# A change to a kernel

A Trainium2 kernel in raw Bass. Each change is traced through the code before it is run; then its result is given, and at the end why.

## The kernel

This version passes the check below. Parts that the changes do not touch are left out, as marked.

~~~python
import concourse.bass as bass
from concourse import mybir
from contextlib import ExitStack
F32 = mybir.dt.float32
F32R = mybir.dt.float32r
BF16 = mybir.dt.bfloat16
I32 = mybir.dt.int32
ALU = mybir.AluOpType
ACT = mybir.ActivationFunctionType
AX = mybir.AxisListType
P = 128
BATCH, T, D = 4, 512, 256
E, F = 8, 256
H = 16
HD = D // H
KT = D // P
FT = F // P
NT = BATCH * T // P
QT = T // P
EPS = 1e-5
# ... lines 21 to 24 left out
RSQRT_SEED = float(0x5F3759DF)
CB = E * FT
NBLOCK = 2 * BATCH
NCH = NBLOCK * CB
LAG = 2
NG, NA = 3, 3
NHID, NHT = 3, 2
NWB, NWD, NSTAGE, NST = 2, 2, 3, 3
GH = 4
GR = H // GH
HT = T // 2
HM = P // HD
Q_PARTS = (0, 0, 0, 1, 1, 2)
K_PARTS = (0, 1, 2, 0, 1, 0)
KROWS = len(Q_PARTS) * HD
SROWS = KROWS + 2
LAYOUT = [[(0, 0, 0)], [(1, 0, 0)], [(0, 1, 0), (0, 3, 384)], [(1, 1, 0), (1, 3, 384)],
          [(0, 2, 0), (1, 2, 256)]]
WHERE = {(h, j): (k, c) for k, row in enumerate(LAYOUT) for h, j, c in row}
# ... lines 44 to 52 stand in the diff
    def __init__(self, eng, sem):
        self.eng, self.sem, self.count = eng, sem, 0
    def __call__(self, ins):
        self.count += 1
        ins.then_inc(self.sem, 1)
        self.eng.wait_ge(self.sem, self.count)
M0, PERIOD = 27.1, 4.55
def schedule():
    at = []
    def put(t, *items):
        at.extend((t, it) for it in items)
    for n in range(NCH):
# ... lines 65 to 72 left out
        put(n + 0.85, ("hi", n))
        put(n + 1.35, ("lo", n))
    for q in range(NBLOCK):
# ... lines 76 to 110 stand in the diff
        put(max(2 * m - 1.7, wt_at[m // E] + 0.35), ("wb", m))
        if m >= E:
            put(2 * m + 0.1, ("wdl", m))
# ... lines 114 to 121 stand in the diff
            put(head + 2.3 * f, ("x", b, f))
            for u in range(4):
                put(head + 2.3 * f + 0.5 + 0.4 * u, ("qk", b, f, u))
# ... lines 125 to 149 left out
        for before, it in zip(uses, uses[NA:]):
# ... lines 151 to 156 left out
                break
    return [(x, it) for it, x in t.items()]
# ... lines 159 to 165 stand in the diff
}
def order_of(at, engine):
# ... lines 168 to 175 stand in the diff
            return ctx.enter_context(nc.sbuf_tensor(name, shape, dt))
        def sem(name):
            return ctx.enter_context(nc.semaphore(name))
# ... lines 179 to 181 left out
            return nc.dram_tensor(name, shape, dt, kind="Internal").ap()
        at = schedule()
# ... lines 184 to 189 stand in the diff
                if it[2] in latest:
                    XN_BEFORE[it] = latest[it[2]]
                latest[it[2]] = ("xt" if it[0] == "ln" else "x",) + it[1:]
        x_res = sb("x_res", [P, NT, D])
# ... lines 194 to 196 left out
        wa = sb("wa", [P, 4, KT, 2 * D], F32R)
        wr = sb("wr", [P, KT, 2 * E], F32R)
        temp = sb("temp", [P, 1])
# ... lines 200 to 208 stand in the diff
        stats = sb("stats", [P, NT, 6])
        mv = sb("mv", [P, NT, 2])
# ... lines 211 to 217 stand in the diff
        hid = [sb(f"hid{i}", [P, T]) for i in range(NHID)]
        ht_hi = [sb(f"ht_hi{i}", [P, T], F32R) for i in range(NHT)]
        ht_lo = [sb(f"ht_lo{i}", [P, T], F32R) for i in range(NHT)]
        wb = [sb(f"wb{i}", [P, T]) for i in range(NWB)]
        wt = sb("wt", [QT * E, P])
# ... lines 223 to 225 left out
        zone = sb("zone", [P, QT, E])
        ndist = sb("ndist", [P, QT, E])
        near = sb("near", [P, 2, QT, E])
# ... lines 229 to 235 left out
        k_st = sb("k_st", [P, NST, GH, T], BF16)
# ... lines 237 to 239 left out
        junk = sb("junk", [P, NA, T], BF16)
        mx = [sb(f"mx{i}", [P, GH * QT]) for i in range(2)]
# ... lines 242 to 247 stand in the diff
        x2_lo = sb("x2_lo", [P, KT, T], F32R)
        parts = [sb(f"parts{i}", [P, 3, HT], BF16) for i in range(2)]
        rest = sb("rest", [P, HT])
        def over(name, shape, dt, at):
            return nc.alloc_sbuf_tensor_at(name, shape, dt, offset=at)
        ct_hi = [over(f"ct_hi{i}", [P, KT, HT], F32R, x2_at + 2048 * i) for i in range(2)]
# ... lines 254 to 262 stand in the diff
        wts_dram = dram("wts_rows", (NBLOCK, E, QT, P), F32)
        wd_dram = dram("wd_parts", (E, P, FT * 2 * D), F32)
        qk_dram = dram("qk_parts", (BATCH, 2 * KT, 3, P, T), BF16)
        x_in = [sem(f"x_in{b}") for b in range(BATCH)]
        small_in = sem("small_in")
        stage_in = [sem(f"stage_in{i}") for i in range(NSTAGE)]
        consts = sem("consts")
# ... lines 270 to 273 left out
        a_hi = sem("a_hi")
# ... lines 275 to 281 stand in the diff
        gu_full = sem("gu_full")
        gu_free = sem("gu_free")
        tanh_done = sem("tanh_done")
        hw_done = sem("hw_done")
# ... lines 286 to 291 stand in the diff
        st_done = sem("st_done")
# ... lines 293 to 296 left out
        te_done = sem("te_done")
# ... lines 298 to 304 stand in the diff
        qk_m = sem("qk_m")
        qk_l = sem("qk_l")
        qk_st = [sem(f"qk_st{i}") for i in range(2)]
        st_ld = [sem(f"st_ld{i}") for i in range(NST)]
# ... lines 309 to 313 left out
        out_sem = sem("out_sem")
        def full(it):
            return USE[it] + 1
        def rbank(it):
            return ra[USE[it] % NA]
        def emptied(it):
            return ra_free[USE[it] % NA], USE[it] // NA + 1
        def loads_of(n, ring, first):
            return sum(1 for k in range(first, n + 1) if k % ring == n % ring)
        with nc.Block() as block:
            @block.tensor
            def _(pe):
# ... lines 326 to 329 left out
                for it in PE_ORDER:
# ... lines 331 to 354 left out
                    if kind == "d":
# ... lines 356 to 365 left out
                        w_hi, w_lo = wd[m % NWD][:, f, 0:D], wd[m % NWD][:, f, D:2 * D]
                        b_ = dn[i // 2][:, i % 2 * D:(i % 2 + 1) * D]
                        h_hi, h_lo = (h[n % NHT][:, i * P:(i + 1) * P] for h in (ht_hi, ht_lo))
                        mm(b_, h_hi, w_hi, start=k == 0 and i % 2 == 0, stop=False, skip_group_check=True)
                        mm(b_, h_hi, w_lo, start=False, stop=False, skip_group_check=True)
# ... lines 371 to 376 stand in the diff
                            pe.wait_ge(ln_done, 2 * (2 * it[1] + m + 1))
                        else:
                            pe.wait_ge(aln_done, 2 * (2 * it[1] + m + 1))
                        for i in range(2):
                            for c in range(KT):
                                last = transpose(o[:, (2 * c + i) * P:(2 * c + i + 1) * P],
# ... lines 383 to 398 left out
                    if kind == "qk":
# ... lines 400 to 404 left out
                        for c in range(KT):
                            w_hi, w_lo = (wa[:, w, c, s * D + m * P:s * D + (m + 1) * P] for s in range(2))
                            mm(o[:, 0:HT], w_hi, x2_hi[:, c, tok], start=c == 0, stop=False)
                            mm(o[:, 0:HT], w_hi, x2_lo[:, c, tok], start=False, stop=False)
                            last = mm(o[:, 0:HT], w_lo, x2_hi[:, c, tok], start=False, stop=c == KT - 1)
                        last.then_inc(ra_full, 1)
                    if kind in ("v", "wo"):
                        w = 2 if kind == "v" else 3
# ... lines 413 to 428 stand in the diff
                        G, hh, i = b * GR + g, s // QT, s % QT
                        if s == 0:
                            pe.wait_ge(st_ld[G % NST], 32 * len(Q_PARTS) * (G // NST + 1))
                        mm(o[:, 0:(i + 1) * P], q_st[0:KROWS, G % NST, hh, i * P:(i + 1) * P],
                           k_st[0:KROWS, G % NST, hh, 0:(i + 1) * P], start=True, stop=True).then_inc(ra_full, 1)
                    if kind == "mt":
                        G = it[1] * GR + it[2]
                        pe.wait_ge(*emptied(("max", it[1], it[2], GH * QT - 1)))
                        transpose(o[0:GH * QT, 0:P], mx[G % 2][:, :]).then_inc(ra_full, 1)
                    if kind == "exp":
# ... lines 439 to 445 stand in the diff
                            hh = 2 * pr + hp
                            last = mm(o[:, c:c + T - j * P], k_st[0:SROWS, G % NST, hh, j * P:(j + 1) * P],
                                      q_st[0:SROWS, G % NST, hh, j * P:T], start=True, stop=True)
                        last.then_inc(ra_full, 1)
                    if kind == "pv":
                        b, g = it[1:]
                        G = b * GR + g
# ... lines 453 to 466 left out
                    if kind == "t2":
                        b, p = it[1:]
                        pe.wait_ge(*emptied(("t1", b, GR - 1)))
                        for i in range(2):
                            for c in range(KT):
                                last = transpose(o[:, (2 * c + i) * P:(2 * c + i + 1) * P],
                                                 cn[:, 2 * p + i, c * P:(c + 1) * P])
                        last.then_inc(ra_full, 1)
            @block.scalar
            def _(act):
                act.dma_start(stage_r[:, :, :], A["Wr"].rearrange("(k p) e -> p k e", p=P)).then_inc(small_in, 16)
# ... lines 478 to 484 stand in the diff
                for it in ACT_ORDER:
                    kind = it[0]
                    if kind in RING:
                        o, freed = rbank(it), ra_free[USE[it] % NA]
# ... lines 489 to 499 stand in the diff
                        nc.scalar.activation(wgu_hi[:, e, :, :], stage[e % NSTAGE][:, :, 0:2 * F],
                                             ACT.Copy).then_inc(g_hi, 1)
# ... lines 502 to 508 left out
                    if kind == "sa":
# ... lines 510 to 512 left out
                        for w in range(2):
                            ins = nc.scalar.activation(wa[:, 2 * k + w, :, 0:D], stage[i][:, :, w * D:(w + 1) * D],
                                                       ACT.Copy)
# ... lines 516 to 525 stand in the diff
                            ins = normalise(xn[m][:, i, :], b * QT + 2 * m + i)
                            ins.then_inc(ln_done if kind == "ln" else aln_done, 1)
                    if kind == "xt":
                        q, m = it[1:]
                        nc.scalar.activation(xt_hi[q % 2][:, :, m * HT:(m + 1) * HT],
                                             o[:, :].rearrange("p (c t) -> p c t", c=KT),
# ... lines 532 to 538 stand in the diff
                        nc.scalar.activation(near[:, 0, :, :], ndist[:, :, :], ACT.Exp, scale=1.0 / 0.1)
                        nc.scalar.activation(near[:, 1, :, :], ndist[:, :, :], ACT.Exp, scale=1.0 / 0.3).then_inc(te_done, 1)
                    if kind == "wt":
                        q = it[1]
# ... lines 543 to 548 stand in the diff
                        if n >= NHID:
                            act.wait_ge(lo_done, n - NHID + 1)
                        nc.scalar.activation(hid[n % NHID][:, :], gu[2 * n % NG][:, :], ACT.Tanh,
                                             scale=0.5).then_inc(tanh_done, 1)
# ... lines 553 to 564 left out
                    if kind == "qk":
                        b, f, u = it[1:]
                        k, bias = b * 8 + f * 4 + u, (bq, bk)[u % 2]
                        if k >= 2:
                            act.wait_ge(qk_st[k % 2], 16 * (k // 2))
                        nc.scalar.activation(parts[k % 2][:, 0, :], o[:, 0:HT], ACT.Identity,
                                             bias=bias[:, u // 2:u // 2 + 1]).then_inc(qk_h, 1)
                    if kind == "ql":
                        b, f, u = it[1:]
                        k = b * 8 + f * 4 + u
                        act.wait_ge(*emptied(("qk", b, f, u)))
# ... lines 576 to 582 stand in the diff
                                                   o[:, :].rearrange("p (i h c) -> p i h c", i=2, c=HD), ACT.Copy)
                        ins.then_inc(freed, 1)
                    if kind == "mt":
                        G = it[1] * GR + it[2]
# ... lines 587 to 589 left out
                    if kind == "mx":
                        G = it[1] * GR + it[2]
# ... lines 592 to 609 left out
                    if kind == "t2":
# ... lines 611 to 613 left out
                        nc.scalar.activation(ct_hi[p][:, :, :], o[:, :].rearrange("p (c t) -> p c t", c=KT),
                                             ACT.Copy).then_inc(chi_done, 1)
            @block.vector
            def _(dve):
                link = Chain(dve, own)
# ... lines 619 to 647 stand in the diff
                    link(nc.vector.tensor_tensor(eq[a3], eq[a3], rev[a3], ALU.mult))
                    link(nc.vector.tensor_reduce(out=top[:, :], in_=eq[a3], axis=AX.X, op=ALU.max))
                def route_piece(q, k):
                    if k == 0:
# ... lines 652 to 654 left out
                        nc.vector.scalar_tensor_tensor(out=ndist[a3], in0=inh[a3], scalar=-1.0, in1=inh[a3],
                                                       op0=ALU.mult, op1=ALU.min).then_inc(nd_done, 1)
                        link(nc.vector.scalar_tensor_tensor(out=zone[a3], in0=th[a3], scalar=2.0 * LOWER - 1.0, in1=zone[a3],
# ... lines 658 to 681 stand in the diff
                            dve.wait_ge(ra_full, full(("wt", q - 1)))
                        nc.vector.scalar_tensor_tensor(out=wts[:, :, :].rearrange("p e i -> p i e"), in0=zone[a3],
                                                       scalar=0.25, in1=wide(sums[:, 3, :]), op0=ALU.mult,
                                                       op1=ALU.mult).then_inc(wts_done, 1)
                for it in DVE_ORDER:
                    kind = it[0]
                    if kind in RING:
                        o, freed = rbank(it), ra_free[USE[it] % NA]
                    if kind == "small":
# ... lines 691 to 702 stand in the diff
                        nc.vector.tensor_tensor(wgu_lo[:, e, :, :], stage[e % NSTAGE][:, :, 0:2 * F],
# ... lines 704 to 709 left out
                    if kind == "sa":
# ... lines 711 to 713 left out
                        for w in range(2):
# ... lines 715 to 733 stand in the diff
                        dve.wait_ge(xhi_done, 2 * q + m + 1)
                        nc.vector.tensor_tensor(xt_lo[q % 2][:, :, half], o[:, :].rearrange("p (c t) -> p c t", c=KT),
                                                f32(xt_hi[q % 2][:, :, half]), ALU.subtract).then_inc(freed, 1)
# ... lines 737 to 748 left out
                    if kind == "h":
# ... lines 750 to 753 left out
                        nc.vector.tensor_tensor(tb, tb, gu[(2 * n + 1) % NG][:, :], ALU.mult).then_inc(gu_free, 1)
# ... lines 755 to 762 stand in the diff
                        b, f = it[1:]
                        dve.wait_ge(x2hi_done, 2 * b + f + 1)
                        half = slice(f * HT, (f + 1) * HT)
                        nc.vector.tensor_tensor(x2_lo[:, :, half], o[:, :].rearrange("p (c t) -> p c t", c=KT),
                                                f32(x2_hi[:, :, half]), ALU.subtract).then_inc(freed, 1)
                    if kind == "qk":
                        b, f, u = it[1:]
                        k, bias = b * 8 + f * 4 + u, (bq, bk)[u % 2]
# ... lines 771 to 782 left out
                    if kind == "max":
# ... lines 784 to 790 stand in the diff
                                                       accum_out=mx[(b * GR + g) % 2][:, s:s + 1]).then_inc(freed, 1)
                    if kind == "mt":
                        dve.wait_ge(mh_done, it[1] * GR + it[2] + 1)
                        nc.vector.tensor_tensor(mp[:, 1, :], o[0:GH * QT, 0:P], mp[:, 0, :], ALU.subtract).then_inc(freed, 1)
# ... lines 795 to 804 left out
                    if kind == "t2":
                        dve.wait_ge(chi_done, 2 * it[1] + it[2] + 1)
                        nc.vector.tensor_tensor(ct_lo[it[2]][:, :, :], o[:, :].rearrange("p (c t) -> p c t", c=KT),
                                                f32(ct_hi[it[2]][:, :, :]), ALU.subtract).then_inc(freed, 1)
# ... lines 809 to 814 stand in the diff
            def _(pool):
                chain = Chain(pool, consts)
# ... lines 817 to 838 stand in the diff
                        tb = hid[n % NHID][:, :]
                        pool.wait_ge(gu_free, 2 * n + 2)
                        pool.wait_ge(wb_ld[m % NWB], 16 * (m // NWB + 1))
# ... lines 842 to 854 left out
            def _(sp):
                for it in SP_ORDER:
# ... lines 857 to 884 left out
                    if kind == "wdl":
                        m = it[1]
                        e = m % E
                        sp.wait_ge(wd_st[e % NWD], 16 * (e // NWD + 1))
                        if m - NWD < E:
                            sp.wait_ge(wd_st[(m - NWD) % NWD], 16 * ((m - NWD) // NWD + 1))
# ... lines 891 to 905 stand in the diff
                        b, f, u = it[1:]
                        k = b * 8 + f * 4 + u
                        sp.wait_ge(qk_l, k + 1)
                        sp.dma_start(qk_dram[b, u, :, :, f * HT:(f + 1) * HT].rearrange("c p t -> p c t"),
                                     parts[k % 2][:, :, :]).then_inc(qk_st[k % 2], 16)
                    if kind == "st":
# ... lines 912 to 918 left out
                        for w, (stack, parts_of) in enumerate(((q_st, Q_PARTS), (k_st, K_PARTS))):
                            for j, part in enumerate(parts_of):
                                sp.dma_start(stack[j * HD:(j + 1) * HD, G % NST, :, :],
                                             qk_dram[b, 2 * m + w, part][heads, :].rearrange("(h f) t -> f h t", f=HD)
                                             ).then_inc(st_ld[G % NST], 16)
# ... lines 924 to 933 stand in the diff
    from concourse.bass_utils import run_bass_kernel_spmd
    def raw(name):
        return np.asarray(inputs["L0_" + name])
    def row(name):
        return np.ascontiguousarray(np.broadcast_to(raw(name)[None, :], (P, raw(name).shape[0])))
    arrays = {
# ... lines 940 to 946 left out
        "WkT": np.ascontiguousarray(raw("attn_Wk").T),
        "WvT": np.ascontiguousarray(raw("attn_Wv").T),
# ... lines 949 to 955 stand in the diff
         for n, a in arrays.items()}
    out = nc.dram_tensor("out_x", (BATCH * T, D), F32, kind="ExternalOutput").ap()
# ... lines 958 to 960 left out
~~~

## The check

Each version is built for the chip and then run in the instruction-level simulator with its race detector on. The run must end, and the outputs must be finite and agree with the reference within bounds. A version can fail by a data race, a semaphore race, a deadlock, NaN or inf, wrong values, a read of memory that it has not written, or a refusal by the build. The simulator fills memory that was never written with NaN and refuses most reads of bytes that still belong to an earlier tile. The race detector takes semaphore waits and drains, with what follows from them, as order. Queue order serves between TensorE's matmuls and transposes, except in the row-tile case below; on another engine it does not order a compute instruction's write after an earlier compute instruction's read, whatever the distance. It also counts as data races, when nothing orders them, two engines on one PSUM bank and 32-partition quadrant, reads included; two matmuls from different row tiles of one tiling mode into one bank and quadrant; and two Pool instructions in which different Q7 cores both read or both write the same 16 partitions, the cores being counted from each operand's start partition. A wait on an engine's compute instruction covers its earlier compute instructions. Most reads of SBUF or PSUM bytes last written under another tensor's name are refused, padding included.

## Change 1, to the kernel above

~~~diff
--- before.py
+++ after.py
@@ -44,9 +44,10 @@
 PB = len(LAYOUT)
 GB = 2 * PB
 MASKS = 3
-CONSTS = 9
-ROUTE_PIECES = 5
-RSTD_PIECES = 4
+CONSTS = 7
+ROUTE_PIECES = 8
+NEWTON = 3
+STATS_OF = [(0, 1), (1, BATCH)] + 2 * [(b, b + 1) for b in range(BATCH)]
 def f32(ap):
     return ap.bitcast(F32)
 class Chain:
@@ -76,35 +77,49 @@
         put(CB * (q + 1) + LAG - 1 + 0.95, ("add", q))
     for e in range(E):
         put(2 * e - 7.5 if e else -20, ("ld", e))
-        put(2 * e - 3.0 if e else -8.6, ("sg", e))
+        put(2 * e - 3.0 if e else -9.45, ("sg", e))
         put(2 * e + 0.05 if e >= NWD else 2 * e - 2.02, ("sd", e))
         put(2 * e + 0.2, ("wds", e))
     for k in range(2):
         put(2 * (E + k) - 5.5, ("la", k))
         put(2 * (E + k) - 1.0, ("sa", k))
-    for b, t in enumerate((-21, -6.0, -1.0, 3.0)):
+    for b, t in enumerate((-21, -6.0, 0.9, 1.8)):
         put(t, ("ldx", b))
     wt_at = {0: 1.0}
-    put(-9.4, ("small",))
+    put(-9.35, ("small",))
+    put(17.8, ("bias",))
     put(-9.3, ("ln", 0, 0), ("ln", 0, 1))
     put(-9.2, ("xt", 0, 0), ("xt", 0, 1))
     put(-8.3, ("z", 0))
     put(1.0, ("wt", 0))
-    for k in range(RSTD_PIECES):
-        put(-9.5, ("rstd", 0, k))
+    put(-9.52, ("stats", 0, 0))
+    put(-9.51, ("stats", 0, 1))
+    put(-9.5, ("var", 0))
+    put(-9.49, ("newton", 0, 0))
+    put(-9.48, ("newton", 0, 1))
+    for j in range(6):
+        put(3.6 + 0.2 * j, ("stats", 1, j))
+    put(4.9, ("var", 1))
+    put(5.1, ("newton", 1, 0))
+    put(5.4, ("newton", 1, 1))
     for k in range(ROUTE_PIECES):
-        put(-7.9 + 0.1 * k, ("route", 0, k))
+        put(-7.9 + 0.05 * k, ("route", 0, k))
     for q in range(1, NBLOCK):
         start = CB * (q - 1) + {4: 2.2, 6: 6.8, 7: 8.2}.get(q, 5.0)
-        for k in range(RSTD_PIECES):
-            put(start + 0.25 * k, ("rstd", q, k))
+        if q >= BATCH:
+            s = q - BATCH + 2
+            put(start, ("stats", s, 0))
+            put(start + 0.2, ("stats", s, 1))
+            put(start + 0.4, ("var", s))
+            put(start + 0.6, ("newton", s, 0))
+            put(start + 0.85, ("newton", s, 1))
         put(start + 1.2, ("ln", q, 0))
         put(start + 1.4, ("ln", q, 1))
         put(start + 2.0, ("xt", q, 0))
         put(start + 2.4, ("xt", q, 1))
         put(start + 3.0, ("z", q))
         for k in range(ROUTE_PIECES):
-            put(start + 3.75 + 0.35 * k, ("route", q, k))
+            put(start + 3.75 + 0.23 * k, ("route", q, k))
         wt_at[q] = start + 5.8
         put(wt_at[q], ("wt", q))
     for m in range(NBLOCK * E):
@@ -114,8 +129,14 @@
     for b in range(BATCH):
         meet = [M0 + PERIOD * (b * GR + g) for g in range(GR + 1)]
         head = meet[0] - (9.8 if b else 7.65)
-        for k in range(RSTD_PIECES):
-            put(head - 1.4 + 0.25 * k, ("arstd", b, k))
+        s = BATCH + 2 + b
+        put(head - 1.4, ("stats", s, 0))
+        put(head - 1.2, ("stats", s, 1))
+        put(head - 1.1, ("var", s))
+        put(head - 0.95, ("newton", s, 0))
+        put(head - 0.7, ("newton", s, 1))
+        for m in range(2):
+            put(head + 3.0 + 2.0 * m, ("xb", b, m))
         put(head - 0.4, ("aln", b, 0))
         put(head - 0.2, ("aln", b, 1))
         for f in range(2):
@@ -159,7 +180,7 @@
 DELAY = {
     "act": {"t": 0.19, "hi": 0.34, "xt": 0.12, "x": 0.12, "route": -0.25, "wt": 0.08, "qk": 0.14, "ql": 0.16, "v": 0.45,
             "max": 0.0, "mt": 0.08, "exp": 0.06, "pv": 0.48, "t2": 0.12},
-    "dve": {"t": 0.32, "h": 0.19, "add": 0.07, "xt": 0.25, "x": 0.25, "z": 0.38, "qk": 0.26, "ql": 0.26, "max": 0.05,
+    "dve": {"bias": 0.2, "t": 0.32, "h": 0.19, "add": 0.07, "xt": 0.25, "x": 0.25, "z": 0.38, "qk": 0.26, "ql": 0.26, "max": 0.05,
             "mt": 0.2, "t1": 0.12, "t2": 0.24, "wo": 0.4},
     "pool": {"exp": 0.2},
     "sp": {"wt": 0.2, "ql": 0.4, "add": 0.3},
@@ -168,8 +189,8 @@
     late = DELAY.get(engine, {})
     return [it for _, it in sorted(((t + late.get(it[0], 0.0), it) for t, it in at), key=lambda x: x[0])]
 LAST = {k: "act" for k in ("wt", "v", "exp", "pv")} | {
-    k: "dve" for k in ("xt", "x", "z", "qk", "max", "mt", "t1", "t2", "wo")}
-RING = ("xt", "z", "wt", "x", "qk", "v", "max", "mt", "exp", "pv", "t1", "t2", "wo")
+    k: "dve" for k in ("bias", "xt", "x", "z", "qk", "max", "mt", "t1", "t2", "wo")}
+RING = ("bias", "xt", "z", "wt", "x", "qk", "v", "max", "mt", "exp", "pv", "t1", "t2", "wo")
 def build(nc, A, out):
     with ExitStack() as ctx:
         def sb(name, shape, dt=F32):
@@ -184,6 +205,10 @@
         PE_ORDER, ACT_ORDER, DVE_ORDER, POOL_ORDER, SP_ORDER = (
             order_of(at, e) for e in ("pe", "act", "dve", "pool", "sp"))
         USE = {it: k for k, it in enumerate(it for it in PE_ORDER if it[0] in RING)}
+        ends = [it[1] for it in POOL_ORDER if it[0] == "newton" and it[2] == 1]
+        STATS_DONE = {("ln", q): ends.index(min(q, 1) if q < BATCH else q - BATCH + 2) + 1 for q in range(NBLOCK)}
+        STATS_DONE |= {("aln", b): ends.index(BATCH + 2 + b) + 1 for b in range(BATCH)}
+        VAR_DONE = {it[1]: k + 1 for k, it in enumerate(it for it in DVE_ORDER if it[0] == "var")}
         XN_BEFORE, latest = {}, {}
         for it in ACT_ORDER:
             if it[0] in ("ln", "aln"):
@@ -200,9 +225,8 @@
         half_rt = sb("half_rt", [P, 1])
         bq = sb("bq", [P, KT])
         bk = sb("bk", [P, KT])
-        rows = sb("rows", [2, 2, D], F32R)
-        ones = sb("ones", [2, P], F32R)
-        sel = sb("sel", [2, 1])
+        bv = sb("bv", [P, KT])
+        bias_all = sb("bias_all", [P, D])
         ident = sb("ident", [P, P])
         rev = sb("rev", [P, QT, E])
         mask = sb("mask", [P, T], BF16)
@@ -211,7 +235,7 @@
         var = sb("var", [P, NT])
         rstd = sb("rstd", [P, NT])
         shift = sb("shift", [P, NT])
-        ntmp = sb("ntmp", [P, QT])
+        ntmp = sb("ntmp", [P, NT])
         xn = [sb(f"xn{i}", [P, 2, D]) for i in range(2)]
         xt_hi = [sb(f"xt_hi{i}", [P, KT, T], F32R) for i in range(2)]
         xt_lo = [sb(f"xt_lo{i}", [P, KT, T], F32R) for i in range(2)]
@@ -242,6 +266,7 @@
         mp = sb("mp", [GH * QT, 2, P], BF16)
         cx = sb("cx", [P, T])
         rec = sb("rec", [P, QT * GH])
+        cn_at = nc.sbuf_base
         cn = sb("cn", [P, QT, D])
         x2_at = nc.sbuf_base
         x2_hi = sb("x2_hi", [P, KT, T], F32R)
@@ -254,9 +279,9 @@
         ct_lo = [over(f"ct_lo{i}", [P, KT, HT], F32R, x2_at + 4096 + 2048 * i) for i in range(2)]
         stage = [over(f"stage{i}", [P, KT, 3 * D], F32, probs_at + 6144 * i) for i in range(NSTAGE)]
         stage_r = over("stage_r", [P, KT, E], F32, x2_at + 5120)
-        rows_in = over("rows_in", [2, 2, D], F32, x2_at)
-        rows_hi = over("rows_hi", [2, 2, D], F32R, x2_at + 2048)
-        ones_f = over("ones_f", [2, P], F32, x2_at + 4096)
+        bv_hi = over("bv_hi", [P, KT, P], F32R, cn_at)
+        bv_lo = over("bv_lo", [P, KT, P], F32R, cn_at + 1024)
+        minus = over("minus", [96, 2 * NST * GH * T // 96], BF16, x2_at)
         gu = [bank(f"gu{i}") for i in range(NG)]
         dn = [bank(f"dn{i}") for i in range(2)]
         ra = [bank(f"ra{i}") for i in range(NA)]
@@ -275,7 +300,13 @@
         a_lo = sem("a_lo")
         r_hi = sem("r_hi")
         r_lo = sem("r_lo")
-        rows_done = sem("rows_done")
+        rt_done = sem("rt_done")
+        minus_in = sem("minus_in")
+        bv_done = sem("bv_done")
+        bias_done = sem("bias_done")
+        var_done = sem("var_done")
+        newton = sem("newton")
+        xb_done = sem("xb_done")
         wd_st = [sem(f"wd_st{i}") for i in range(NWD)]
         wd_ld = [sem(f"wd_ld{i}") for i in range(NWD)]
         wb_ld = [sem(f"wb_ld{i}") for i in range(NWB)]
@@ -286,6 +317,7 @@
         hi_done = sem("hi_done")
         lo_done = sem("lo_done")
         down_done = sem("down_done")
+        half_done = sem("half_done")
         x_done = sem("x_done")
         ra_full = sem("ra_full")
         ra_free = [sem(f"ra_free{i}") for i in range(NA)]
@@ -298,7 +330,6 @@
         wts_done = sem("wts_done")
         w_st = sem("w_st")
         own = sem("own")
-        ast_done = sem("ast_done")
         aln_done = sem("aln_done")
         x2hi_done = sem("x2hi_done")
         qk_h = sem("qk_h")
@@ -371,6 +402,8 @@
                         last = mm(b_, h_lo, w_hi, start=False, stop=k == CB - 1, skip_group_check=True)
                         if i == QT - 1:
                             last.then_inc(down_done, 1)
+                        if k == CB - 1 and i == 1:
+                            last.then_inc(half_done, 1)
                     if kind in ("xt", "x"):
                         m = it[2]
                         if kind == "xt":
@@ -413,16 +446,23 @@
                         hi, lo = (x2_hi, x2_lo) if kind == "v" else (ct_hi[it[2]], ct_lo[it[2]])
                         if kind == "wo":
                             pe.wait_ge(*emptied(("t2",) + it[1:]))
-                        pe.wait_ge(rows_done, 2)
                         for i in range(2):
                             first = it[2] * HT if kind == "v" else 0
                             b_, tok = o[:, i * D:(i + 1) * D], slice(first + i * P, first + (i + 1) * P)
-                            mm(b_, ones[:, :], rows[:, w - 2, :], start=True, stop=False)
                             for c in range(KT):
                                 w_hi, w_lo = wa[:, w, c, 0:D], wa[:, w, c, D:2 * D]
-                                mm(b_, hi[:, c, tok], w_hi, start=False, stop=False)
+                                mm(b_, hi[:, c, tok], w_hi, start=c == 0, stop=False)
                                 mm(b_, hi[:, c, tok], w_lo, start=False, stop=False)
                                 last = mm(b_, lo[:, c, tok], w_hi, start=False, stop=c == KT - 1)
+                        last.then_inc(ra_full, 1)
+                    if kind == "bias":
+                        pe.wait_ge(bv_done, 2)
+                        pe.wait_ge(a_lo, 2)
+                        for c in range(KT):
+                            w_hi, w_lo = wa[:, 3, c, 0:D], wa[:, 3, c, D:2 * D]
+                            mm(o[:, 0:D], bv_hi[:, c, :], w_hi, start=c == 0, stop=False)
+                            mm(o[:, 0:D], bv_hi[:, c, :], w_lo, start=False, stop=False)
+                            last = mm(o[:, 0:D], bv_lo[:, c, :], w_hi, start=False, stop=c == KT - 1)
                         last.then_inc(ra_full, 1)
                     if kind == "max":
                         b, g, s = it[1:]
@@ -439,7 +479,7 @@
                         b, g, r = it[1:]
                         G, pr = b * GR + g, r // PB
                         if r == 0 and G == 0:
-                            pe.wait_ge(consts, CONSTS)
+                            pe.wait_ge(minus_in, 32)
                         if r == 0:
                             pe.wait_ge(mx_ld[G % NST], 32 * (G // NST + 1))
                         for hp, j, c in LAYOUT[r % PB]:
@@ -478,7 +518,8 @@
                 act.dma_start(temp[:, :], A["temp"]).then_inc(small_in, 16)
                 act.dma_start(bq[:, :], A["bq"]).then_inc(small_in, 16)
                 act.dma_start(bk[:, :], A["bk"]).then_inc(small_in, 16)
-                act.dma_start(rows_in[:, :, :], A["rows"]).then_inc(small_in, 16)
+                act.dma_start(bv[:, :], A["bv"]).then_inc(small_in, 16)
+                act.dma_start(bias_all[:, :], A["bo"]).then_inc(small_in, 16)
                 def normalise(dst, t):
                     return nc.scalar.activation(dst, x_res[:, t, :], ACT.Identity, scale=rstd[:, t:t + 1],
                                                 bias=shift[:, t:t + 1])
@@ -489,11 +530,17 @@
                     if kind in ("xt", "wt", "x", "qk", "v", "mt", "exp", "pv", "t2"):
                         act.wait_ge(ra_full, full(it))
                     if kind == "small":
-                        act.wait_ge(small_in, 80)
+                        act.wait_ge(small_in, 96)
                         nc.scalar.activation(wr[:, :, 0:E], stage_r[:, :, :], ACT.Copy).then_inc(r_hi, 1)
-                        nc.scalar.activation(rows_hi[:, :, :], rows_in[:, :, :], ACT.Copy).then_inc(r_hi, 1)
-                        act.wait_ge(consts, 3)
-                        nc.scalar.activation(ones[:, :], ones_f[:, :], ACT.Copy).then_inc(rows_done, 1)
+                        act.wait_ge(consts, CONSTS)
+                        for c in range(2):
+                            act.dma_start(k_st[KROWS + c:KROWS + c + 1, :, :, :].rearrange("a s h t -> a (s h t)"),
+                                          minus[48 * c:48 * (c + 1), :]).then_inc(minus_in, 16)
+                    if kind == "bias":
+                        act.wait_ge(consts, 2)
+                        for c in range(KT):
+                            ins = nc.scalar.activation(bv_hi[:, c, :], ident[:, :], ACT.Identity, scale=0.0, bias=bv[:, c:c + 1])
+                        ins.then_inc(bv_done, 1)
                     if kind == "sg":
                         e = it[1]
                         act.wait_ge(stage_in[e % NSTAGE], 48 * (e // NSTAGE + 1))
@@ -516,10 +563,7 @@
                         ins.then_inc(a_hi, 1)
                     if kind in ("ln", "aln"):
                         b, m = it[1] % BATCH, it[2]
-                        if kind == "ln":
-                            act.wait_ge(st_done, it[1] + 1)
-                        else:
-                            act.wait_ge(ast_done, b + 1)
+                        act.wait_ge(st_done, STATS_DONE[it[:2]])
                         if it in XN_BEFORE:
                             act.wait_ge(ra_full, full(XN_BEFORE[it]))
                         for i in range(2):
@@ -532,7 +576,7 @@
                                              ACT.Copy).then_inc(xhi_done, 1)
                     if kind == "route" and it[2] == 0:
                         act.wait_ge(*emptied(("z", it[1])))
-                        act.wait_ge(rows_done, 2)
+                        act.wait_ge(rt_done, 1)
                         nc.scalar.activation(th[:, :, :], z[:, :, :], ACT.Tanh, scale=half_rt[:, 0:1]).then_inc(th_done, 1)
                     if kind == "route" and it[2] == 1:
                         act.wait_ge(nd_done, it[1] + 1)
@@ -543,6 +587,14 @@
                         if q > 0:
                             act.wait_ge(w_st, 16 * q)
                         nc.scalar.activation(wt[:, :], o[0:QT * E, 0:P], ACT.Copy).then_inc(freed, 1)
+                        if q == 0:
+                            act.wait_ge(*emptied(it))
+                            act.dma_start(wts_dram[q].rearrange("e i t -> (e i) t"), wt[:, :]).then_inc(w_st, 16)
+                    if kind == "wb" and it[1] < NWB:
+                        m = it[1]
+                        act.wait_ge(w_st, 16)
+                        act.dma_start(wb[m][:, :], wts_dram[0, m].rearrange("i t -> (i t)").unsqueeze(0).to_broadcast([P, T])
+                                      ).then_inc(wb_ld[m], 16)
                     if kind == "t":
                         n = it[1]
                         act.wait_ge(gu_full, 2 * n + 1)
@@ -576,7 +628,7 @@
                         nc.scalar.activation(parts[k % 2][:, 1, :], rest[:, :], ACT.Copy).then_inc(qk_m, 1)
                     if kind == "v":
                         b, f = it[1:]
-                        act.wait_ge(consts, 8)
+                        act.wait_ge(consts, 6)
                         if b > 0:
                             act.wait_ge(ra_full, full(("pv", b - 1, GR - 1)))
                         ins = nc.scalar.activation(vf[:, 2 * f:2 * f + 2, :, 0:HD],
@@ -619,29 +671,6 @@
                 a3 = (slice(None),) * 3
                 def wide(ap):
                     return ap.unsqueeze(2).to_broadcast([P, QT, E])
-                def rstd_piece(b, k):
-                    tile = slice(b * QT, (b + 1) * QT)
-                    y, v, tmp = rstd[:, tile], var[:, tile], ntmp[:, :]
-                    if k < 2:
-                        for t in range(b * QT + 2 * k, b * QT + 2 * k + 2):
-                            ins = nc.vector.bn_stats(stats[:, t, :], x_res[:, t, :])
-                        link(ins)
-                    if k == 1:
-                        for t in range(b * QT, (b + 1) * QT):
-                            ins = nc.vector.bn_aggr(mv[:, t, :], stats[:, t, :])
-                        link(ins)
-                    if k == 2:
-                        link(nc.vector.tensor_scalar(v, mv[:, tile, 1], EPS, None, ALU.add))
-                        link(nc.vector.tensor_scalar(y.bitcast(I32), v.bitcast(I32), -0.5, RSQRT_SEED, ALU.mult, ALU.add))
-                    for _ in range((0, 0, 1, 2)[k]):
-                        link(nc.vector.tensor_tensor(tmp, y, v, ALU.mult))
-                        link(nc.vector.scalar_tensor_tensor(out=tmp, in0=tmp, scalar=-0.5, in1=y, op0=ALU.mult,
-                                                            op1=ALU.mult))
-                        link(nc.vector.scalar_tensor_tensor(out=y, in0=tmp, scalar=1.5, in1=y, op0=ALU.add,
-                                                            op1=ALU.mult))
-                    if k == 3:
-                        return nc.vector.scalar_tensor_tensor(out=shift[:, tile], in0=mv[:, tile, 0], scalar=-1.0, in1=y,
-                                                              op0=ALU.mult, op1=ALU.mult)
                 def best(vals):
                     link(nc.vector.tensor_reduce(out=top[:, :], in_=vals, axis=AX.X, op=ALU.max))
                     link(nc.vector.tensor_tensor(eq[a3], vals, wide(top[:, :]), ALU.is_equal))
@@ -658,24 +687,27 @@
                                                             op0=ALU.is_ge, op1=ALU.mult))
                     if k == 1:
                         best(ndist[a3])
+                    if k == 2:
                         link(nc.vector.tensor_tensor(pick[a3], rev[a3], wide(top[:, :]), ALU.is_equal))
                         link(nc.vector.scalar_tensor_tensor(out=second[a3], in0=pick[a3], scalar=MASKED, in1=ndist[a3],
                                                             op0=ALU.mult, op1=ALU.add))
-                    if k == 2:
+                    if k == 3:
                         best(second[a3])
+                    if k == 4:
+                        dve.wait_ge(te_done, q + 1)
+                        nc.vector.tensor_tensor(near[:, 0, :, :], near[:, 0, :, :], zone[a3], ALU.mult)
                         link(nc.vector.tensor_tensor(eq[a3], rev[a3], wide(top[:, :]), ALU.is_equal))
                         link(nc.vector.tensor_tensor(pick[a3], pick[a3], eq[a3], ALU.add))
-                    if k == 3:
-                        dve.wait_ge(te_done, q + 1)
-                        nc.vector.tensor_tensor(near[:, 0, :, :], near[:, 0, :, :], zone[a3], ALU.mult)
                         link(nc.vector.tensor_tensor(near[:, 1, :, :], near[:, 1, :, :], pick[a3], ALU.mult))
+                    if k == 5:
                         link(nc.vector.tensor_reduce(out=sums[:, 0:2, :], in_=near[:, :, :, :], axis=AX.X, op=ALU.add))
                         link(nc.vector.tensor_scalar(sums[:, 2, :], sums[:, 0, :], 1e-8, None, ALU.is_lt))
-                    if k == 4:
+                    if k == 6:
                         nc.vector.tensor_tensor(pick[a3], near[:, 1, :, :], wide(sums[:, 2, :]), ALU.mult)
                         link(nc.vector.tensor_tensor(sums[:, 3, :], sums[:, 1, :], sums[:, 2, :], ALU.mult))
                         nc.vector.tensor_tensor(zone[a3], near[:, 0, :, :], pick[a3], ALU.add)
                         link(nc.vector.tensor_tensor(sums[:, 3, :], sums[:, 3, :], sums[:, 0, :], ALU.add))
+                    if k == 7:
                         link(nc.vector.tensor_scalar(sums[:, 3, :], sums[:, 3, :], 1e-8, None, ALU.max))
                         link(nc.vector.reciprocal(sums[:, 3, :], sums[:, 3, :]))
                         if q > 0:
@@ -691,12 +723,17 @@
                         dve.wait_ge(r_hi, 1)
                         nc.vector.tensor_tensor(wr[:, :, E:2 * E], stage_r[:, :, :], f32(wr[:, :, 0:E]),
                                                 ALU.subtract).then_inc(r_lo, 1)
-                        dve.wait_ge(r_hi, 2)
-                        dve.wait_ge(consts, 5)
-                        link(nc.vector.scalar_tensor_tensor(out=rows[:, :, :], in0=f32(rows_hi[:, :, :]), scalar=sel[:, 0:1],
-                                                            in1=rows_in[:, :, :], op0=ALU.mult, op1=ALU.add))
+                        dve.wait_ge(consts, 3)
                         link(nc.vector.reciprocal(half_rt[:, :], temp[:, :]))
-                        nc.vector.tensor_scalar(half_rt[:, :], half_rt[:, :], 0.5, None, ALU.mult).then_inc(rows_done, 1)
+                        nc.vector.tensor_scalar(half_rt[:, :], half_rt[:, :], 0.5, None, ALU.mult).then_inc(rt_done, 1)
+                    if kind == "bias":
+                        dve.wait_ge(bv_done, 1)
+                        for c in range(KT):
+                            ins = nc.vector.tensor_scalar(bv_lo[:, c, :], f32(bv_hi[:, c, :]), -1.0, bv[:, c:c + 1], ALU.mult,
+                                                          ALU.add)
+                        ins.then_inc(bv_done, 1)
+                        dve.wait_ge(ra_full, full(it))
+                        nc.vector.tensor_tensor(bias_all[:, :], o[:, 0:D], bias_all[:, :], ALU.add).then_inc(freed, 1)
                     if kind == "sg":
                         e = it[1]
                         dve.wait_ge(g_hi, e + 1)
@@ -715,19 +752,28 @@
                             ins = nc.vector.tensor_tensor(wa[:, 2 * k + w, :, D:2 * D], stage[i][:, :, w * D:(w + 1) * D],
                                                           f32(wa[:, 2 * k + w, :, 0:D]), ALU.subtract)
                         ins.then_inc(a_lo, 1)
-                    if kind in ("rstd", "arstd"):
-                        q, k = it[1:]
-                        b = q % BATCH
-                        if k == 0 and kind == "rstd" and q < BATCH:
+                    if kind == "stats":
+                        k, j = it[1:]
+                        first = STATS_OF[k][0] * QT + 2 * j
+                        b = first // QT
+                        if k < 2 and j % 2 == 0:
                             dve.wait_ge(x_in[b], 16)
-                        if k == 0 and kind == "rstd" and q >= BATCH:
+                        if 2 <= k < BATCH + 2 and j == 0:
                             dve.wait_ge(*emptied(("wo", b, 0)))
                             dve.wait_ge(*emptied(("wo", b, 1)))
-                        if k == 0 and kind == "arstd":
+                        if k >= BATCH + 2 and j == 0:
                             dve.wait_ge(x_done, 2 * b + 2)
-                        ins = rstd_piece(b, k)
-                        if ins is not None:
-                            ins.then_inc(st_done if kind == "rstd" else ast_done, 1)
+                        for t in range(first, first + 2):
+                            ins = nc.vector.bn_stats(stats[:, t, :], x_res[:, t, :])
+                        link(ins)
+                    if kind == "var":
+                        tile = slice(STATS_OF[it[1]][0] * QT, STATS_OF[it[1]][1] * QT)
+                        for t in range(tile.start, tile.stop):
+                            ins = nc.vector.bn_aggr(mv[:, t, :], stats[:, t, :])
+                        link(ins)
+                        link(nc.vector.tensor_scalar(var[:, tile], mv[:, tile, 1], EPS, None, ALU.add))
+                        nc.vector.tensor_scalar(rstd[:, tile].bitcast(I32), var[:, tile].bitcast(I32), -0.5, RSQRT_SEED,
+                                                ALU.mult, ALU.add).then_inc(var_done, 1)
                     if kind == "xt":
                         q, m = it[1:]
                         half = slice(m * HT, (m + 1) * HT)
@@ -755,8 +801,8 @@
                     if kind == "add":
                         q = it[1]
                         b = q % BATCH
-                        dve.wait_ge(down_done, CB * (q + 1))
                         for m in range(2):
+                            dve.wait_ge(*((half_done, q + 1) if m == 0 else (down_done, CB * (q + 1))))
                             xt = x_res[:, b * QT + 2 * m:b * QT + 2 * m + 2, :].rearrange("p i d -> p (i d)")
                             nc.vector.tensor_tensor(xt, dn[m][:, :], xt, ALU.add).then_inc(x_done, 1)
                     if kind == "x":
@@ -784,7 +830,7 @@
                         b, g, s = it[1:]
                         w = (s % QT + 1) * P
                         if b + g + s == 0:
-                            dve.wait_ge(consts, 7)
+                            dve.wait_ge(consts, 5)
                         dve.wait_ge(ra_full, full(it))
                         nc.vector.tensor_tensor_reduce(out=junk[:, USE[it] % NA, 0:w], in0=o[:, 0:w], in1=mask[:, T - w:T], scale=1.0,
                                                        scalar=-3.0e38, op0=ALU.add, op1=ALU.max,
@@ -809,6 +855,7 @@
                     if kind == "wo":
                         b, p = it[1:]
                         xt = x_res[:, b * QT + 2 * p:b * QT + 2 * p + 2, :].rearrange("p i d -> p (i d)")
+                        dve.wait_ge(xb_done, 2 * b + p + 1)
                         dve.wait_ge(ra_full, full(it))
                         nc.vector.tensor_tensor(xt, o[:, :], xt, ALU.add).then_inc(freed, 1)
             @block.gpsimd
@@ -817,22 +864,40 @@
                 chain(nc.gpsimd.memset(ident[:, :], 0.0))
                 chain(nc.gpsimd.affine_select(out=ident[:, :], in_=ident[:, :], compare_op=ALU.not_equal, fill=1.0, base=0,
                                               pattern=[[-1, P]], channel_multiplier=1))
-                chain(nc.gpsimd.memset(ones_f[:, :], 1.0))
-                chain(nc.gpsimd.iota(sel[:, :], pattern=[[0, 1]], base=0, channel_multiplier=-1,
-                                     allow_small_or_imprecise_dtypes=True))
                 chain(nc.gpsimd.iota(rev[:, :, :], pattern=[[0, QT], [-1, E]], base=E, channel_multiplier=0,
                                      allow_small_or_imprecise_dtypes=True))
                 chain(nc.gpsimd.memset(mask[:, :], 0.0))
                 chain(nc.gpsimd.affine_select(out=mask[:, T - P:T], in_=mask[:, T - P:T], compare_op=ALU.is_ge, fill=MASKED,
                                               base=0, pattern=[[-1, P]], channel_multiplier=1))
                 chain(nc.gpsimd.memset(vf[:, :, :, HD:2 * HD], 1.0))
-                chain(nc.gpsimd.memset(k_st[KROWS:SROWS, :, :, :], -1.0))
+                chain(nc.gpsimd.memset(minus[:, :], -1.0))
                 assert chain.count == CONSTS
                 def keep_causal(view, n):
                     nc.gpsimd.affine_select(out=view, in_=view, compare_op=ALU.is_ge, fill=0.0, base=0,
                                             pattern=[[0, n], [1, P]], channel_multiplier=-1).then_inc(mk_done, 1)
+                link = Chain(pool, newton)
                 for it in POOL_ORDER:
                     kind = it[0]
+                    if kind == "newton":
+                        k, half = it[1:]
+                        tile = slice(STATS_OF[k][0] * QT, STATS_OF[k][1] * QT)
+                        y, v, tmp = rstd[:, tile], var[:, tile], ntmp[:, tile]
+                        pool.wait_ge(var_done, VAR_DONE[k])
+                        for _ in range((2, 1)[half]):
+                            link(nc.gpsimd.tensor_tensor(tmp, y, v, ALU.mult))
+                            link(nc.gpsimd.tensor_tensor(tmp, tmp, y, ALU.mult))
+                            link(nc.gpsimd.tensor_scalar(tmp, tmp, -0.5, 1.5, ALU.mult, ALU.add))
+                            link(nc.gpsimd.tensor_tensor(y, tmp, y, ALU.mult))
+                        if half == 1:
+                            link(nc.gpsimd.tensor_tensor(tmp, mv[:, tile, 0], y, ALU.mult))
+                            nc.gpsimd.tensor_scalar(shift[:, tile], tmp, -1.0, None, ALU.mult).then_inc(st_done, 1)
+                    if kind == "xb":
+                        b, m = it[1:]
+                        xt = x_res[:, b * QT + 2 * m:b * QT + 2 * m + 2, :]
+                        pool.wait_ge(aln_done, 2 * (2 * b + m + 1))
+                        pool.wait_ge(*emptied(("bias",)))
+                        nc.gpsimd.tensor_tensor(xt, xt, bias_all[:, :].unsqueeze(1).to_broadcast([P, 2, D]),
+                                                ALU.add).then_inc(xb_done, 1)
                     if kind == "hi":
                         n = it[1]
                         m = n // FT
@@ -891,15 +956,14 @@
                         sp.wait_ge(down_done, FT * (m - NWD + 1))
                         sp.dma_start(f32(wd[m % NWD][:, :, :]).rearrange("p f d -> p (f d)"), wd_dram[e]
                                      ).then_inc(wd_ld[m % NWD], 16)
-                    if kind == "wt":
+                    if kind == "wt" and it[1] > 0:
                         q = it[1]
                         sp.wait_ge(*emptied(it))
                         sp.dma_start(wts_dram[q].rearrange("e i t -> (e i) t"), wt[:, :]).then_inc(w_st, 16)
-                    if kind == "wb":
+                    if kind == "wb" and it[1] >= NWB:
                         m = it[1]
                         sp.wait_ge(w_st, 16 * (m // E + 1))
-                        if m >= NWB:
-                            sp.wait_ge(hw_done, FT * (m - NWB + 1))
+                        sp.wait_ge(hw_done, FT * (m - NWB + 1))
                         src = wts_dram[m // E, m % E].rearrange("i t -> (i t)").unsqueeze(0).to_broadcast([P, T])
                         sp.dma_start(wb[m % NWB][:, :], src).then_inc(wb_ld[m % NWB], 16)
                     if kind == "ql":
@@ -924,10 +988,11 @@
                     if kind == "add" and it[1] >= BATCH:
                         q = it[1]
                         b = q % BATCH
-                        sp.wait_ge(x_done, 2 * q + 2)
-                        sp.dma_start(out[b * T:(b + 1) * T, :].rearrange("(i p) d -> p i d", p=P),
-                                     x_res[:, b * QT:(b + 1) * QT, :]).then_inc(out_sem, 16)
-                sp.wait_ge(out_sem, 16 * BATCH)
+                        for m in range(2):
+                            sp.wait_ge(x_done, 2 * q + m + 1)
+                            sp.dma_start(out[b * T + m * HT:b * T + (m + 1) * HT, :].rearrange("(i p) d -> p i d", p=P),
+                                         x_res[:, b * QT + 2 * m:b * QT + 2 * m + 2, :]).then_inc(out_sem, 16)
+                sp.wait_ge(out_sem, 32 * BATCH)
 def kernel(**inputs):
     import numpy as np
     import concourse.bacc as bacc
@@ -949,7 +1014,8 @@
         "WoT": np.ascontiguousarray(raw("attn_Wo").T),
         "bq": np.ascontiguousarray(raw("attn_bq").reshape(KT, P).T),
         "bk": np.ascontiguousarray(raw("attn_bk").reshape(KT, P).T),
-        "rows": np.ascontiguousarray(np.broadcast_to(np.stack([raw("attn_bv"), raw("attn_bo")])[None], (2, 2, D))),
+        "bv": np.ascontiguousarray(raw("attn_bv").reshape(KT, P).T),
+        "bo": row("attn_bo"),
     }
     nc = bacc.Bacc("TRN2", target_bir_lowering=False, num_devices=1, dynamic_dma_scratch_size=1024)
     A = {n: nc.dram_tensor("in_" + n, a.shape, mybir.dt.from_np(a.dtype), kind="ExternalInput").ap()
~~~

### Trace

1. The diff in order.
- Constants: CONSTS 7, ROUTE_PIECES 8, new STATS_OF.
- Schedule: stats/var/newton/xb/bias items; `sg 0`, `small` and `ldx` moved.
- DELAY, LAST, RING: `bias` added.
- Maps: STATS_DONE, VAR_DONE.
- Buffers: `rows`, `ones`, `sel` removed; `bv`, `bias_all`, overlays `bv_hi`, `bv_lo` at cn_at and `minus` at x2_at added; `ntmp` widened.
- Semaphores: rt_done, minus_in, bv_done, bias_done, var_done, newton, xb_done, half_done.
- PE: half_done, v/wo without the bias matmul, a bias matmul, exp waits minus_in.
- ACT: new loads, two minus DMAs, bv_hi, first wt store and wb loads.
- DVE: stats and var, regrouped route, bias, split add, wo waits xb_done.
- Pool: new constants, newton, xb.
- SP: wt/wb of the first block skipped, output halved. Host: arrays bv and bo.

2. Do the consts counts fit? Pool issues: 1 ident memset, 2 ident select, 3 rev, 4 mask memset, 5 mask select, 6 vf, 7 minus. DVE uses rev after 3 and mask after 5. ACT uses vf after 6, ident after 2 and minus after 7. All match.

3. Is the statistics chain sound? STATS_OF has 2+4+4 = 10 entries. For k=1, j=0,2,4 give first = 4, 8, 12, waiting x_in[1], [2], [3]. `ln` q=0 maps to set 0, q=1..3 to set 1, q=4 to set 2, `aln` b to 6+b, each turned into a position in Pool order. Newton waits `var_done`, itself a position in DVE order. Each Pool step is linked through `newton`, and the shift write increments st_done after y is linked, so ACT sees both. At q=0 DVE needs nothing from newton before `var`. ACT's `small` waits consts 7, which Pool issues before any newton. No cycle shows.

4. Three multiply steps compute tmp = 1.5 - 0.5*v*y*y, then y = y*tmp, three rounds in all (2+1), as before. The operands are SBUF fp32 on the same partitions, so Q7 cores do not cross.

5. Does the bias algebra hold? Softmax rows sum to one, so bv passes through attention and becomes Wo*bv + bo. `bv_hi[:, c, :]` is 0*ident + bv, broadcast over 128 columns; the matmul gives [128, 256] in one bank. bv_done goes 1 (ACT), then 2 (DVE), and PE waits 2 and a_lo 2. DVE adds the product into bias_all, which holds bo, and frees the bank; RING and LAST both name `bias`. Its read of bv and bias_all follows ACT's small_in 96 through bv_done. `sa` 1 at 17.0 precedes 17.8.

6. bv_hi/bv_lo lie in cn. DVE waits full(bias) before any later cn work, so PE has finished reading. The size of probs, and so whether stage reaches cn, is left out.

7. xb: Pool waits aln_done 2*(2b+m+1), two increments per item, then emptied(bias). DVE's wo waits xb_done 2b+p+1. For b=0, xb stands at 22.45, after the bias. For the last, b=3, m=1, the counts are 16 and 8. Ordered.

8. half_done rises at i=1 of the last chunk, and `i // 2` is 0 there, so dn[0] is complete. PE then writes dn[1], another bank. Output: 4*2 DMAs of 16 make 128 = 32*BATCH.

9. First wt/wb: ACT stores wt after emptied(wt 0), w_st reaches 16, and ACT issues wb[0], wb[1] after w_st 16. SP's first wb is m=2 after hw_done 2. For q=1 ACT waits w_st 16 before rewriting wt. This closes.

10. Route pieces: near0 is written before three linked steps in piece 4, and piece 5 follows a link. Piece 6 has zone read pick after a link. The order matches the data.

11. The minus DMAs. Shape: 2*3*4*512/96 = 128 columns, 256 bytes per partition over 96 partitions. Each DMA moves 48*128 = 6144 elements into a row of 3*4*512 = 6144. Memset and DMA both use the name `minus`. The consumer side is `pe.wait_ge(minus_in, 32)` before exp 0, while `max` reads only rows 0:96. That side is ordered.

12. Who next writes the source bytes? `minus` is at x2_at+0..255, and x2_hi is allocated there. ACT's `("x", 0, 0)` fills x2_hi for the first half, whose c=0 block is bytes 0..1023. Is the DMA's read finished by then? ACT issued it in `small` and does not wait minus_in. The only wait on minus_in in the whole diff is PE's at exp with G == 0, near 27. The x item stands at head = 19.45, and exp depends on its result through qk and st. So that wait cannot order the x write.

13. Could another wait carry it? The ACT x branch is left out, but the diff does not alter it and minus_in is new, so it cannot name it. ACT does wait w_st 16 for a later DMA on the same queue. The Trainium skill, on DMA queues, says completion is not FIFO per issuing engine, because one DMA spreads over k ≤ 16 rings, and names the DMA's own completion semaphore as the order to rely on. The later store's count therefore does not prove that both minus reads ended. The old rows_in and ones_f at this place were read by engine instructions tied by rows_done; that tie is gone, and a DMA reads here now.

14. Weighing. The write of x2_hi over bytes a DMA may still be reading has no semaphore path on any schedule, and a happens-before detector should report it even though some 29 time units lie between. The doubt is whether the detector lets a later wait on the same DMA queue cover earlier transfers. No sure fault was found elsewhere. Forecast: a data race on minus against x2_hi.

Verdict before the run: it fails with a data race (chance of passing: 38 in 100).

### Result

The version deadlocked.

~~~text
DeadlockException: Deadlock detected!
simulate(): machine quiescent with 21 timeline(s) still parked — deadlock:
  Core 0: ACT waits for PL, PL waits for ACT.
  Core 0: ACT is stuck at I-5919 (Activation, kernel.py:610): hw_done (Sem133) is 0 and must be >= 1. PL I-9843 (TensorT
~~~

## Trying a fix

ACT is stuck on `hw_done` at 0 where it must be 1. The message is cut in the PL line. The likely cycle is ACT's `("hi", 0)` waiting for Pool's product, while Pool waits for `wb_ld[0]` in its own `("hi", 0)`. Change 1 moved the loads of `wb[0]` and `wb[1]` from SP to ACT under `if kind == "wb" and it[1] < NWB`. Their time is max(2 * m - 1.7, 1.0 + 0.35) = 1.35, and ACT has no delay for `wb`. ACT's `("hi", 0)` stands at 0.85 + 0.34 = 1.19, so ACT blocks before issuing the load that Pool needs. A repair that leaves the loads on ACT can sort both after ACT's `("wt", 0)` at 1.08 and before 1.19. An ACT delay of -0.2 gives 1.15 and leaves SP's order alone. Step 9 missed this placement.

~~~diff
--- before.py
+++ after.py
@@ -179,5 +179,5 @@
     return [(x, it) for it, x in t.items()]
 DELAY = {
-    "act": {"t": 0.19, "hi": 0.34, "xt": 0.12, "x": 0.12, "route": -0.25, "wt": 0.08, "qk": 0.14, "ql": 0.16, "v": 0.45,
+    "act": {"t": 0.19, "hi": 0.34, "xt": 0.12, "x": 0.12, "route": -0.25, "wt": 0.08, "wb": -0.2, "qk": 0.14, "ql": 0.16, "v": 0.45,
             "max": 0.0, "mt": 0.08, "exp": 0.06, "pv": 0.48, "t2": 0.12},
     "dve": {"bias": 0.2, "t": 0.32, "h": 0.19, "add": 0.07, "xt": 0.25, "x": 0.25, "z": 0.38, "qk": 0.26, "ql": 0.26, "max": 0.05,
~~~

ACT now stores `wt` at 1.08, waits for `w_st` 16, issues both loads at 1.15 and only then reaches `("hi", 0)` at 1.19, so Pool can raise `hw_done`. Later `wb` items do nothing on ACT, and no count changes. The deadlock may have hidden the reuse of the bytes of `minus` by `x2_hi`. The `w_st` wait covers a later store that likely uses the same rings, so those reads are probably ordered. Other left-out placements remain a smaller risk. Chance of passing: 76 in 100.

The patched version passed the check.

The run confirms that sorting the two loads at 1.15 removes the cycle; the patched version was not run on a chip. The patch cures the fault and adds no wait. The loads stay on ACT, so the change gives up nothing, but the order rests on margins of 0.07 after `wt` and 0.04 before `hi`. These are the times as `put` gives them; the left-out lines of `schedule` may shift them. Another time in `put` for the first two `wb` items would serve too, if it sorts them after ACT's `wt` and before its `hi`; before `wt`, ACT would wait for a store that stands later in its own order. ACT's wait on `hw_done` was read from the message, since its line is left out.

## Why change 1 failed

An engine cannot pass a wait whose increment depends on an instruction that stands later in its own order. This comes from the code and the message. Before the change SP issued these two loads from its own order, and ACT's copy of `wt`, on which they depend through SP's store, sorts before ACT's `hi`, so ACT's wait could not hold them back. A chip would hang too (not run), since the cycle lies in the program's own semaphores.

The trace in hindsight. Step 9 went wrong. It checked `w_st` and `wt`, then closed with "This closes" without placing the moved `wb` items in ACT's order. ACT's own wait on `hw_done` is not printed, but the delay entry `"hi": 0.34` shows `hi` among ACT's items, and SP's wait on `hw_done` before reloading `wb` ties that semaphore to Pool's use of the buffer.

Step 1 says that SP skips the `wb` items of the first block; SP skips only the first two, as `it[1] >= NWB` shows. Steps 13 and 14 claimed a race of `minus` against `x2_hi`, step 14 on every schedule. The patched version keeps those lines, and the check passes. Step 13 relied on completion not being FIFO without working out k. The `minus` DMAs have 48 source rows and 6144 elements in the destination row, and the later `wt` store has 32 rows, so all likely run on the same 16 engines. Within one ring a later packet's write comes after an earlier packet's read. ACT waits for `w_st` 16 before `wb`, well before `x`, so that likely orders the bytes on a chip too (not run).

To carry over. When a DMA issue moves to another engine's queue, work out its sorted position there, and check that no wait which that engine meets before the moved DMA depends on it, directly or through other engines.
